# A change to a kernel

A Trainium2 kernel in raw Bass. Each change is traced through the code before it is run; then its result is given, and at the end why.

## The inputs

From the reference program:

~~~python
kernel_name = 'mk_decoder_preln_d1_seqx_r4_fce3a7'
~~~

The reference program's inputs, by name, type and shape:

~~~text
x: float32 [4, 512, 512]
ctx_1024: float32 [4, 512, 256]
L0_attn_g_norm: float32 [512]
L0_attn_Wq: float32 [512, 2048]
L0_attn_Wkv: float32 [512, 256]
L0_attn_Wout: float32 [2048, 512]
L0_attn_g_out: float32 [512]
L0_xattn_in_proj_w: float32 [512, 256]
L0_xattn_conv_w: float32 [512, 4]
L0_xattn_conv_b: float32 [512]
L0_xattn_x_proj_w: float32 [48, 512]
L0_xattn_dt_proj_w: float32 [512, 16]
L0_xattn_dt_proj_b: float32 [512]
L0_xattn_A_log: float32 [512, 16]
L0_xattn_D: float32 [512]
L0_ffn_gate_weight: float32 [32, 512]
L0_ffn_gate_up_proj: float32 [32, 384, 512]
L0_ffn_down_proj: float32 [32, 512, 192]
L0_ffn_layer_alpha: float32 []
~~~

## The kernel

This version passes the check below. Parts that the changes do not touch are left out, as marked.

~~~python
from contextlib import ExitStack
import numpy as np
import concourse.bass as bass
from concourse import mybir
F32 = mybir.dt.float32
F32R = mybir.dt.float32r
I32 = mybir.dt.int32
U32 = mybir.dt.uint32
ALU = mybir.AluOpType
ACT = mybir.ActivationFunctionType
AX = mybir.AxisListType.X
P = 128
NB, T, D = 4, 512, 512
TT, KT = T // P, D // P
H, DH = 16, 128
G = H // 4
GROUP = 4 * DH
DM, DI, DS, DC, DR = 256, 512, 16, 4, 16
ET, MT = DI // P, DM // P
XD = DR + 2 * DS
NE, INTER, TOPK, TAU = 32, 192, 8, 0.05
NTOK = NB * T
CAP = NTOK
MIN_BLK = 2
QUAD = 4
LIST_COLS = NE + 1
# ... lines 27 to 33 stand in the diff
N_RAW, N_SPLIT = 4, 4
W_PARTS = ((0, W_EXP * 3 // 10), (W_EXP * 3 // 10, W_EXP))
# ... lines 36 to 45 left out
C_ID, C_TRI, C_ONE = 0, P, 2 * P
C_BASE, C_REV, C_TOK = 3 * P, 3 * P + NE, 3 * P + 2 * NE
C_BLK = C_TOK + NB * TT
C_ROW, C_ADD = C_BLK + 2, C_BLK + 4
# ... lines 50 to 55 stand in the diff
    def __init__(self, jobs, norms, job0, norm0, step0):
        self.jobs, self.norms, self.job0, self.norm0, self.step0, self.steps = jobs, norms, job0, norm0, step0, 0
# ... lines 58 to 66 left out
def constants():
# ... lines 68 to 73 left out
    c[:, C_REV:C_REV + NE] = NE - np.arange(NE)[None, :]
    c[:, C_TOK:C_BLK] = p[:, None] + P * np.arange(NB * TT)[None, :]
    blk = p[:, None] + P * np.arange(2)[None, :]
# ... lines 77 to 83 stand in the diff
    with ctx:
        def sb(name, shape, dt=F32):
            return ctx.enter_context(nc.sbuf_tensor(name, shape, dt))
        def sem(name):
# ... lines 88 to 94 stand in the diff
        wq_dram = dram("wq_dram", [G, P, 2, KT, GROUP])
        lists = dram("lists", [LIST_ROWS, LIST_COLS])
        xf_dram = dram("xf_dram", [NTOK, D])
# ... lines 98 to 100 left out
        entry = sb("entry", [P, TT, LIST_COLS])
        slot = sb("slot", [P, TT, 8], I32)
        carry = sb("carry", [P, NE])
        row_n = sb("row_n", [P, NE])
        const = sb("const", [P, C_ALL])
        ident, tri, ones = const[:, C_ID:C_ID + P], const[:, C_TRI:C_TRI + P], const[:, C_ONE:C_ONE + P]
        stage_a = ExitStack()
        def sb(name, shape, dt=F32):
            return stage_a.enter_context(nc.sbuf_tensor(name, shape, dt))
# ... lines 110 to 115 stand in the diff
        g_norm = sb("g_norm", [P, KT])
        g_out = sb("g_out", [P, D])
        conv_w = sb("conv_w", [P, ET, DC])
        conv_b = sb("conv_b", [P, ET])
        dt_b = sb("dt_b", [P, ET])
# ... lines 121 to 150 stand in the diff
        wq_raw = o_t[:].rearrange("p h t -> p (h t)").rearrange("p (k n) -> p k n", k=KT)
        wkv_raw = b_bc[:].rearrange("p i t -> p (i t)").rearrange("p (k n) -> p k n", k=KT)
# ... lines 153 to 173 left out
        def sb(name, shape, dt=F32):
            return ctx.enter_context(nc.sbuf_tensor(name, shape, dt))
        w_raw = sb("w_raw", [P, N_RAW, W_EXP])
# ... lines 177 to 185 stand in the diff
        ht_lo = sb("ht_lo", [P, P], F32R)
        y_ring = sb("y_ring", [P, QUAD, D])
        nb_i, nb_f, cum_f, before_f = sb("nb_i", [P, NE], I32), sb("nb_f", [P, NE]), sb("cum_f", [P, NE]), sb("before_f", [P, NE])
# ... lines 189 to 191 left out
        tab = sb("tab", [P, T_LAST + 1], I32)
        blocks = sb("blocks", [1, 6 * P], I32)
        S = {n: sem(n) for n in """
            w_in_sb x_in xfirst_in ctx_in bc_written bc_in0 bc_in1 wkv_in wq_in wq_out0 wq_out1 wq_out2 wq_out3 wq_in0 wq_in1 wout_in0 wout_in1 wout_in2 wout_in3 x2_out
            inp_ps xT_ps kv_ps kT_ps qp_ps qT_ps s_ps pv_ps oT_ps xd_ps dt_ps wout_used op_ps yT_ps fT_ps lg_ps rank_ps
            neg_a_ok act_step rs_ln rs_seed xpad_ok xnT_ok ksq_ok v_ok kT_ok wqhi_ok wkvhi_ok u_ok xd_ok dt_ev sp_e sp_ln qss_ok qT_ok
            exp_ok dA_ok oT_ok sz_ok fT_ok rexp_ok
# ... lines 199 to 209 stand in the diff
        INPUTS_IN_LAST_GROUP = {1: DS - 3}
        block = ctx.enter_context(nc.Block())
        def wait_apart(eng, semaphore, value):
            if isinstance(value, int):
                eng.wait_ge(semaphore, value)
                return
            count = eng.to_reg(value)
            eng.wait_ge(S["w_in_sb"], 16 * N_W)
            eng.wait_ge(semaphore, count)
# ... lines 219 to 227 stand in the diff
            row(NB - 1, row_places(NB - 1, True), True)
        def gate_up_w(w, e):
            return w[:, bass.ds(e % N_SPLIT, 1), 0:GU_COLS].rearrange("p o (k n) -> p (o k) n", k=KT)
        def down_w(w, e):
            return w[:, bass.ds(e % N_SPLIT, 1), GU_COLS:].rearrange("p o (r d) -> p (o r) d", r=2)
        def part_w(w, e, part, ring):
            return w[:, bass.ds(e % ring, 1), W_PARTS[part][0]:W_PARTS[part][1]].rearrange("p o n -> p (o n)")
        @block.sync
        def _(sp):
            def load_ctx(r):
                sp.dma_start(ctx_t[:], a["ctx_t"][bass.ds(r * DM, DM), :].rearrange("(m p) l -> p m l", p=P)).then_inc(S["ctx_in"], 16)
                sp.dma_start(w_in, a["w_in_t"].rearrange("(m p) e -> p m e", p=P)).then_inc(S["ctx_in"], 16)
# ... lines 240 to 290 left out
            def row(b, at, last):
# ... lines 292 to 312 left out
                sp.dma_start(out[bass.ds(b * T, T), :].rearrange("(t p) d -> p t d", p=P), x_sb[:]).then_inc(S["x2_out"], 16)
                wait_apart(sp, S["xf_ok"], b * TT + TT)
                sp.dma_start(xf_dram[bass.ds(b * T, T), :].rearrange("(t p) d -> p t d", p=P), xf[:]).then_inc(S["xf_out"], 16)
                if not last:
# ... lines 317 to 340 stand in the diff
        def _(pe):
            def transpose(out, src):
                return pe.transpose(out, src, ident)
            pe.wait_ge(S["w_in_sb"], 16 * N_W)
            def norm_transposes(r, first, ks):
# ... lines 346 to 351 left out
                for k in ks:
                    if k >= 2:
                        pe.wait_ge(S["xlo_ok"], r * KT + k - 1)
                    for t in range(TT):
                        mm = transpose(bank_q[k % 2][:, t * P:(t + 1) * P], norm[:, t, k * P:(k + 1) * P])
                    mm.then_inc(S["xT_ps"], 1)
            def scan_input(r, first, e):
# ... lines 359 to 363 left out
                for m in range(MT):
                    mm = pe.matmul(bank_q[e % 2][:], w_in[:, m, e * P:(e + 1) * P], ctx_t[:, m, :], start=(m == 0), stop=(m == MT - 1))
                mm.then_inc(S["inp_ps"], 1)
            def keys_values(r, first):
# ... lines 368 to 373 left out
                for t in range(TT):
                    tile = slice(t * P, (t + 1) * P)
                    dst = bank_t[t // 2][:, (t % 2) * 2 * DH:(t % 2 + 1) * 2 * DH]
                    for k in range(KT):
                        pe.matmul(dst, xn_hi[:, k, tile], wkv_hi[:, k, :], start=(k == 0), stop=False)
                        pe.matmul(dst, xn_hi[:, k, tile], wkv_lo[:, k, :], start=False, stop=False)
                        mm = pe.matmul(dst, xn_lo[:, k, tile], wkv_hi[:, k, :], start=False, stop=(k == KT - 1))
                    mm.then_inc(S["kv_ps"], 1)
            def scan_params(r, first):
# ... lines 383 to 386 left out
                for e in range(ET):
                    mm = pe.matmul(bank_t[1][0:XD, :], w_x[:, e, :], state[:, e, :], start=(e == 0), stop=(e == ET - 1))
# ... lines 389 to 509 left out
            def logits(b):
# ... lines 511 to 518 left out
                for t in range(TT):
                    for k in range(KT):
                        mm = pe.matmul(bank_o[0][:, t * NE:(t + 1) * NE], end_s[:, k, t * P:(t + 1) * P], w_gate[:, k, :], start=(k == 0), stop=(k == KT - 1))
                mm.then_inc(S["lg_ps"], 1)
            def ranks(b, last):
# ... lines 524 to 528 left out
                for t in range(TT - 1):
                    mm = pe.matmul(bank_t[0][:, (t + 1) * NE:TT * NE], ones, r["act"][:, t:t + 1, :].to_broadcast([P, TT - 1 - t, NE]),
# ... lines 531 to 545 left out
            def row(b, at, last):
# ... lines 547 to 580 left out
                if not last:
# ... lines 582 to 585 left out
                    pe.wait_ge(S["lgs_ok"], b + 1)
# ... lines 587 to 595 stand in the diff
                mm = pe.matmul(row, cols_f[:, i:i + 1], ident, start=True, stop=True)
            mm.then_inc(S["rows_ps"], 1)
# ... lines 598 to 613 stand in the diff
                for k in range(2):
                    mm = transpose(ht_bank[:, k * P:(k + 1) * P], h_sb[:, k * P:(k + 1) * P])
                mm.then_inc(S["ht_ps"], 1)
            def down(blk, e):
                hi, lo = down_w(w_hi, e), down_w(w_lo, e)
                pe.wait_ge(S["htlo_ok"], blk * 2 + 2)
                pe.wait_ge(S["yb_ok"], blk)
                pe.matmul(y_bank[:], ht_hi[:, 0:P], hi[:, 0, :], start=True, stop=False)
                pe.matmul(y_bank[:], ht_hi[:, 0:P], lo[:, 0, :], start=False, stop=False)
                pe.matmul(y_bank[:], ht_lo[:], hi[:, 0, :], start=False, stop=False)
# ... lines 624 to 646 stand in the diff
            quad(last_quad, True)
        @block.scalar
        def _(act):
            def rs_seed(job, src, scale, eps, w=4):
                act.activation(rs_l[:, 0:w], src, ACT.Ln, scale=scale, bias=eps).then_inc(S["rs_ln"], 1)
                act.wait_ge(S["rs_ln"], job + 1)
                act.activation(rs_y[:, 0:w], rs_l[:, 0:w], ACT.Exp, scale=-0.5).then_inc(S["rs_seed"], 1)
# ... lines 654 to 725 left out
            def decays(r, n):
                act.wait_ge(S["scan_ok"], r * DS + n)
                for e in range(ET):
                    act.activation(dA3[:, e, 1:], delta[:, e, 1:], ACT.Exp,
                                   scale=neg_a[:, bass.ds(n, 1), e:e + 1].rearrange("p a c -> p (a c)")).then_inc(S["dA_ok"], 1)
# ... lines 731 to 733 left out
            def head(r, h, group, j, last_group, at):
# ... lines 735 to 738 left out
                def divide():
                    act.wait_ge(S["oT_ps"], r * H + h)
                    for t in range(TT):
                        act.wait_ge(S["den_ok"], r * H * 2 + h * 2 + (t // 2 + 1))
                        act.activation(o_s[:, t, :], bank_o[t // 2][:, (t % 2) * (DH + 1):(t % 2) * (DH + 1) + DH], ACT.Copy,
                                       scale=den[:, t:t + 1]).then_inc(S["o_ok"], 1)
# ... lines 745 to 765 left out
                if j == 0:
                    act.wait_ge(S["slot_ok"], r)
                act.wait_ge(S["oT_ps"], r * H + h + 1)
                act.activation(o_t[:, bass.ds(h, 1), :].rearrange("p a t -> p (a t)"), bank_t[1][:], ACT.Copy).then_inc(S["oT_ok"], 1)
# ... lines 770 to 773 left out
                elif j in INPUTS_IN_LAST_GROUP:
                    decays(r, INPUTS_IN_LAST_GROUP[j])
# ... lines 776 to 785 stand in the diff
            act.wait_ge(S["w_in_sb"], 16 * N_W)
            act.activation(neg_a[:], neg_a[:], ACT.Exp).then_inc(S["act_step"], 1)
            act.wait_ge(S["act_step"], 1)
            act.activation(neg_a[:], neg_a[:], ACT.Identity, scale=-1.0).then_inc(S["neg_a_ok"], 1)
# ... lines 790 to 794 left out
            act.activation(wkv_hi[:], wkv_raw, ACT.Copy).then_inc(S["wkvhi_ok"], 1)
# ... lines 796 to 815 left out
            def row(b, at, last):
# ... lines 817 to 827 left out
                if last:
# ... lines 829 to 835 stand in the diff
                    scan_u(b + 1)
# ... lines 837 to 846 left out
                for t in range(TT):
                    act.activation(end_s[:, t, :], x_sb[:, t, :], ACT.Silu, scale=rs_r[:, t:t + 1], bias=z_bias[:, t:t + 1]).then_inc(S["sz_ok"], 1)
# ... lines 849 to 854 left out
                for k in range(KT):
                    act.wait_ge(S["fT_ps"], b * KT + k + 1)
                    act.activation(end_s[:, k, :], bank_o[k % 2][:], ACT.Copy).then_inc(S["fT_ok"], 1)
# ... lines 858 to 863 left out
                if not last:
                    q_transposed(b + 1, 0, 0)
# ... lines 866 to 878 stand in the diff
            def ht(blk):
# ... lines 880 to 901 stand in the diff
                if loads:
                    act.wait_ge(S["wlo_ok"], e * 2 + 2)
                    load_part(e + 4, 0)
# ... lines 905 to 911 stand in the diff
                    split(e + 3, 1)
                if loads:
# ... lines 914 to 920 stand in the diff
            expert(NE - 4, True, False)
# ... lines 922 to 925 left out
        def _(dve):
            chain = S["chain"]
            def newton(job, src, scale, eps, w=4):
                n = job * 4
                dve.wait_ge(S["rs_seed"], job + 1)
                dve.tensor_scalar(rs_x[:, 0:w], src, scale, eps, ALU.mult, ALU.add).then_inc(S["nw"], 1)
# ... lines 932 to 954 left out
                def link(ins, apart=False, wait=True):
                    at.steps += 1
                    ins.then_inc(chain, 1)
                    if not wait:
                        return
                    if apart:
                        wait_apart(dve, chain, at.step0 + at.steps)
                    else:
                        dve.wait_ge(chain, at.step0 + at.steps)
# ... lines 964 to 1038 left out
            def head(r, h, group, j, last_group, at):
# ... lines 1040 to 1067 left out
                if not last_group:
                    state_input(r, h + 1, ((j + 1) % 2, group * 2 + (j + 1) // 2))
# ... lines 1070 to 1075 stand in the diff
            dve.wait_ge(S["w_in_sb"], 16 * N_W)
            convolution(0, link)
            norm_lo(0, range(2))
            dve.wait_ge(S["wkvhi_ok"], 1)
            dve.tensor_tensor(wkv_lo[:], wkv_raw, wkv_hi[:].bitcast(F32), ALU.subtract).then_inc(S["wkvlo_ok"], 1)
# ... lines 1081 to 1096 left out
            def row(b, at, last):
# ... lines 1098 to 1106 left out
                for n in range(DS - 2, DS):
                    state_input(b, n, (n % 2, n // 2))
# ... lines 1109 to 1114 stand in the diff
                    for t in range(2):
                        q_norm(b + 1, 0, t, at.job(f"q{t}"))
                    deltas(b + 1, link)
                    k_rest(b + 1)
                norm_stats(at, "o", lambda t: (bank_o + bank_s)[t][:], ready=lambda t: dve.wait_ge(S["op_ps"], b * TT + t + 1))
                for t in range(TT):
                    dve.scalar_tensor_tensor(out=end_s[:, t, :], in0=(bank_o + bank_s)[t][:], scalar=mv[:, t, 0:1], in1=g_out[:],
                                             op0=ALU.subtract, op1=ALU.mult).then_inc(S["on_ok"], 1)
                dve.wait_ge(S["x_in"], b * 16 + 16)
                for t in range(TT):
                    dve.wait_ge(S["on_ok"], b * TT + t + 1)
                    dve.scalar_tensor_tensor(out=x_sb[:, t, :], in0=end_s[:, t, :], scalar=rs_r[:, t:t + 1], in1=x_sb[:, t, :],
                                             op0=ALU.mult, op1=ALU.add).then_inc(S["x1_ok"], 1)
# ... lines 1128 to 1134 left out
                for t in range(TT):
                    dve.wait_ge(S["yT_ps"], b * TT + t + 1)
                    dve.tensor_tensor(x_sb[:, t, :], x_sb[:, t, :], bank_s[t % 2][:], ALU.add).then_inc(S["x2_ok"], 1)
                norm_stats(at, "f", lambda t: x_sb[:, t, :], ready=lambda t: dve.wait_ge(S["x2_ok"], b * TT + t + 1))
# ... lines 1139 to 1145 stand in the diff
                    q_norm(b + 1, 0, 3, at.job("q3"))
                wide = lambda t: t[:].unsqueeze(2).to_broadcast([P, TT, NE])
                exp_row = lambda c: const[:, c:c + NE].unsqueeze(1).to_broadcast([P, TT, NE])
                tt, ts = dve.tensor_tensor, dve.tensor_scalar
                red = lambda dst, src, op, wait=True: link(dve.tensor_reduce(r1[dst][:].unsqueeze(2), src, AX, op), wait=wait)
# ... lines 1151 to 1153 left out
                tt(r["lg"][:], logits, wide(r1["mx"]), ALU.subtract).then_inc(S["lgs_ok"], 1)
# ... lines 1155 to 1198 left out
                ts(slot[:], s8[:], -1.0, float(BIG), ALU.mult, ALU.add).then_inc(S["slot_ok"], 1)
                dve.wait_ge(S["slot_ok"], b + 1)
                link(dve.tensor_reduce(row_n[:].unsqueeze(2), r["act"][:].rearrange("p t e -> p e t"), AX, ALU.add))
                tt(carry[:], carry[:], row_n[:], ALU.add).then_inc(S["carry_ok"], 1)
# ... lines 1203 to 1216 stand in the diff
            dve.wait_ge(S["cnt_ps"], 1)
            step(dve.tensor_scalar(nb_i[:], counts, float((MIN_BLK - 1) * P + 1), float(P - 1), ALU.max, ALU.add))
# ... lines 1219 to 1233 left out
            step(dve.tensor_tensor(cols_f[:, 0:2], at_f[:], const[:, C_ROW:C_ADD], ALU.add))
            step(dve.tensor_tensor(past_f[:], each_blk(before_f), blk_no, ALU.is_equal))
# ... lines 1236 to 1254 stand in the diff
                dve.tensor_tensor(h_sb[:, 0:P], silu_g[:, 0:P], gu_bank[:, INTER:INTER + P], ALU.mult).then_inc(S["h_ok"], 1)
                twice = lambda t: t.unsqueeze(1).to_broadcast([P, 2, half])
                dve.tensor_tensor(h_sb[:, P:].rearrange("p (o c) -> p o c", o=2), twice(silu_g[:, P:]), twice(gu_bank[:, INTER + P:2 * INTER]),
                                  ALU.mult).then_inc(S["h_ok"], 1)
            def ht(blk):
                half = P // 2
# ... lines 1261 to 1293 stand in the diff
            expert(NE - 1, False, True)
        @block.gpsimd
        def _(pool):
# ... lines 1297 to 1301 left out
            def send(t, k, sent):
                pool.indirect_dma_start(out=lists, out_offset=bass.IndirectOffsetOnAxis(ap=slot[:, t, k:k + 1].bitcast(U32), axis=0),
                                        in_=entry[:, t, :], in_offset=None, bounds_check=LIST_ROWS - 1, oob_is_err=False).then_inc(sent, 16)
# ... lines 1305 to 1324 left out
            def send_last(ks):
                for k in ks:
                    for t in range(TT):
                        send(t, k, S[f"sent{k}"])
            def get(r):
                pool.indirect_dma_start(out=x_blk[:, r, :], out_offset=None, in_=xf_dram,
                                        in_offset=bass.IndirectOffsetOnAxis(ap=get_ids[:, r:r + 1].bitcast(U32), axis=0),
                                        bounds_check=NTOK - 1, oob_is_err=False).then_inc(S[f"blk_in{r}"], 16)
# ... lines 1333 to 1362 stand in the diff
    gu = gate_up.transpose(0, 2, 1).reshape(NE, KT, P, 2 * INTER).transpose(0, 2, 1, 3).reshape(NE, P, GU_COLS)
# ... lines 1364 to 1391 left out
~~~

## The check

Each version is built for the chip and then run in the instruction-level simulator with its race detector on. The run must end, and the outputs must be finite and agree with the reference within bounds. A version can fail by a data race, a semaphore race, a deadlock, NaN or inf, wrong values, a read of memory that it has not written, or a refusal by the build. The simulator fills memory that was never written with NaN and refuses most reads of bytes that still belong to an earlier tile. The race detector takes semaphore waits and drains, with what follows from them, as order. Queue order serves between TensorE's matmuls and transposes, except in the row-tile case below; on another engine it does not order a compute instruction's write after an earlier compute instruction's read, whatever the distance. It also counts as data races, when nothing orders them, two engines on one PSUM bank and 32-partition quadrant, reads included; two matmuls from different row tiles of one tiling mode into one bank and quadrant; and two Pool instructions in which different Q7 cores both read or both write the same 16 partitions, the cores being counted from each operand's start partition. A wait on an engine's compute instruction covers its earlier compute instructions. Most reads of SBUF or PSUM bytes last written under another tensor's name are refused, padding included.

## Change 1, to the kernel above

~~~diff
--- before.py
+++ after.py
@@ -27,7 +27,7 @@
 LIST_ROWS = (NE + 1) * CAP
 BIG = 1 << 17
 SENT = TT * TOPK * 16
-T_MORE, T_BEFORE, T_LAST = 0, NE, 2 * NE
+T_MORE, T_LAST = 0, NE
 B_ROW, B_LANDED, B_EXPERT = 0, 2 * P, 4 * P
 GU_COLS = KT * 2 * INTER
 W_EXP = GU_COLS + 2 * D
@@ -50,6 +50,7 @@
 C_ALL = C_ADD + 2
 PADS = CAP // P
 EXP_BLK = NTOK // P + QUAD - 1
+N_META = 2 * QUAD
 MAX_BLK = (NTOK * TOPK // P + MIN_BLK * NE + QUAD - 1) // QUAD * QUAD
 ADDED0 = 3 * 16
 class Places:
@@ -77,7 +78,8 @@
     c[:, C_BLK:C_ROW] = blk
     c[:, C_ROW:C_ADD] = blk * P
     c[:, C_ADD:C_ALL] = ADDED0 + 16 * ((blk + 1) // 2 - 1)
-    c[:, C_ALL + NE::LIST_COLS] = NTOK + (p[:, None] * PADS + np.arange(PADS)[None, :]) % P
+    tokens = NTOK + (p[:, None] * PADS + np.arange(PADS)[None, :]) % P
+    c[:, C_ALL + NE::LIST_COLS] = tokens.astype(np.int32).view(np.float32)
     return c
 def decoder_layer(nc, a):
     ctx = ExitStack()
@@ -88,7 +90,8 @@
             return ctx.enter_context(nc.semaphore(name))
         def dram(name, shape):
             return nc.dram_tensor(name, shape, F32, kind="Internal").ap()
-        bank = [ctx.enter_context(nc.psum_tensor(f"bank{i}", [P, 512], F32)) for i in range(8)]
+        pair = ctx.enter_context(nc.psum_tensor("pair", [P, 2, 512], F32))
+        bank = [pair[:, i, :] for i in range(2)] + [ctx.enter_context(nc.psum_tensor(f"bank{i}", [P, 512], F32)) for i in range(2, 8)]
         bank_q, bank_s, bank_o, bank_t = bank[0:2], bank[2:4], bank[4:6], bank[6:8]
         bank_qT = [bank_t[0], bank_q[0], bank_t[0], bank_q[1]]
         bc_dram = dram("bc_dram", [NB, 2 * DS, T])
@@ -110,6 +113,30 @@
         wq = sb("wq", [P, 2, KT, GROUP], F32R)
         wkv_hi, wkv_lo = sb("wkv_hi", [P, KT, 2 * DH], F32R), sb("wkv_lo", [P, KT, 2 * DH], F32R)
         xn_hi, xn_lo = sb("xn_hi", [P, KT, T], F32R), sb("xn_lo", [P, KT, T], F32R)
+        k_t = sb("k_t", [P, T])
+        k_hi, k_lo = sb("k_hi", [P, T], F32R), sb("k_lo", [P, T], F32R)
+        q_s = sb("q_s", [P, TT, 4, DH])
+        q_t = sb("q_t", [P, 2, T])
+        q_hi, q_lo = sb("q_hi", [P, 2, T], F32R), sb("q_lo", [P, 2, T], F32R)
+        probs = sb("probs", [P, KT, T])
+        delta = sb("delta", [P, ET, T])
+        du = sb("du", [P, ET, T])
+        decay = sb("decay", [P, ET * (T + DC - 1)])
+        x_pad = decay[:, :].rearrange("p (e t) -> p e t", e=ET)
+        dA = decay[:, 0:ET * T]
+        dA3 = dA.rearrange("p (e t) -> p e t", e=ET)
+        dbu = sb("dbu", [P, ET, T])
+        b_bc = sb("b_bc", [P, 2, T])
+        c_bc = sb("c_bc", [P, 2, T])
+        v_aug = sb("v_aug", [P, TT, DH + 1])
+        o_s = sb("o_s", [P, TT, DH])
+        k_n = o_s
+        x_dbl = sb("x_dbl", [XD, T])
+        junk = sb("junk", [P, 4, DH], mybir.dt.bfloat16)
+        wout = sb("wout", [P, 4, D])
+        o_t = sb("o_t", [P, H, T])
+        y = sb("y", [P, ET, T])
+        state = sb("state", [P, ET, T])
         w_x = sb("w_x", [P, ET, XD])
         w_dt = sb("w_dt", [DR, DI])
         w_gate = sb("w_gate", [P, KT, NE])
@@ -121,30 +148,6 @@
         d_skip = sb("d_skip", [P, ET])
         neg_a = sb("neg_a", [P, DS, ET])
         alpha = sb("alpha", [P, 1])
-        k_t = sb("k_t", [P, T])
-        k_hi, k_lo = sb("k_hi", [P, T], F32R), sb("k_lo", [P, T], F32R)
-        v_aug = sb("v_aug", [P, TT, DH + 1])
-        q_s = sb("q_s", [P, TT, 4, DH])
-        q_t = sb("q_t", [P, 2, T])
-        q_hi, q_lo = sb("q_hi", [P, 2, T], F32R), sb("q_lo", [P, 2, T], F32R)
-        probs = sb("probs", [P, KT, T])
-        o_s = sb("o_s", [P, TT, DH])
-        k_n = o_s
-        o_t = sb("o_t", [P, H, T])
-        wout = sb("wout", [P, 4, D])
-        delta = sb("delta", [P, ET, T])
-        du = sb("du", [P, ET, T])
-        y = sb("y", [P, ET, T])
-        decay = sb("decay", [P, ET * (T + DC - 1)])
-        x_pad = decay[:, :].rearrange("p (e t) -> p e t", e=ET)
-        dA = decay[:, 0:ET * T]
-        dA3 = dA.rearrange("p (e t) -> p e t", e=ET)
-        dbu = sb("dbu", [P, ET, T])
-        state = sb("state", [P, ET, T])
-        b_bc = sb("b_bc", [P, 2, T])
-        c_bc = sb("c_bc", [P, 2, T])
-        x_dbl = sb("x_dbl", [XD, T])
-        junk = sb("junk", [P, 4, DH], mybir.dt.bfloat16)
         norm = probs
         x_first = q_s[:].rearrange("p t j d -> p t (j d)")
         ctx_t, w_in = q_t, xf[:, 0:MT, :]
@@ -177,9 +180,9 @@
         w_hi = sb("w_hi", [P, N_SPLIT, W_EXP], F32R)
         w_lo = sb("w_lo", [P, N_SPLIT, W_EXP], F32R)
         x_blk = sb("x_blk", [P, QUAD, D])
-        meta = sb("meta", [P, MAX_BLK + EXP_BLK + QUAD + 1, LIST_COLS])
+        meta = sb("meta", [P, N_META, NE])
         get_ids, add_ids = sb("get_ids", [P, QUAD], I32), sb("add_ids", [P, QUAD], I32)
-        xt_hi, xt_lo = sb("xt_hi", [P, KT, P], F32R), sb("xt_lo", [P, KT, P], F32R)
+        xt_hi, xt_lo = sb("xt_hi", [P, 2, KT, P], F32R), sb("xt_lo", [P, 2, KT, P], F32R)
         silu_g = sb("silu_g", [P, INTER])
         h_sb = sb("h_sb", [P, 2 * P])
         ht_hi = sb("ht_hi", [P, 2 * P], F32R)
@@ -199,11 +202,11 @@
             dve_step bn_ok ag_ok nw ln_a ln_x wqlo_ok wkvlo_ok xlo_ok klo_ok qlo_ok conv_ok kn_ok q_ok scan_ok bc_free o_ok on_ok x1_ok zr_ok ys_ok x2_ok xf_ok dbu_ok den_ok y_ok chain
             lgs_ok act_ok slot_ok
             lists_in xf_out sent sent0 sent1 sent2 sent3 sent4 sent5 sent6 sent7
-            w_in meta_in blk_in0 blk_in1 blk_in2 blk_in3
+            w_in0 w_in1 get_in0 get_in1 get_in2 get_in3 add_in0 add_in1 add_in2 add_in3 blk_in0 blk_in1 blk_in2 blk_in3
             cnt_ps xt_ps gu_ps ht_ps y_ps
             whi_ok xthi_ok silu_ok hthi_ok yb_ok
             cnt_step blank_ok tab_ok cols_ok rows_ps rows_ok wlo_ok xtlo_ok h_ok htlo_ok
-            carry_ok ids_ok added0 added1
+            carry_ok added0 added1
             """.split()}
         N_W = 12
         STATES_IN_LAST_GROUP = {0: DS - 4, 2: DS - 3}
@@ -219,9 +222,8 @@
         def wq_stored(eng):
             for g in range(G):
                 eng.wait_ge(S[f"wq_out{g}"], 2 * 16)
-        def span(eng, e):
-            return (eng.value_load(tab[0:1, bass.ds(e, 1)], min_val=MIN_BLK - 1, max_val=EXP_BLK - 1),
-                    eng.value_load(tab[0:1, bass.ds(e + T_BEFORE, 1)], min_val=0, max_val=MAX_BLK))
+        def more_blocks(eng, e):
+            return eng.value_load(tab[0:1, bass.ds(e + T_MORE, 1)], min_val=MIN_BLK - 1, max_val=EXP_BLK - 1)
         def each_row(eng, row):
             with eng.Fori(0, NB - 1) as b:
                 row(b, row_places(b, False), False)
@@ -317,24 +319,42 @@
                     wait_apart(sp, S["x2_out"], b * 16 + 16)
                     load_x(b + 1)
             each_row(sp, row)
-            def load_quad(q):
-                rows = [sp.value_load(blocks[0:1, bass.ds(q * QUAD + (B_ROW + i), 1)], min_val=0, max_val=LIST_ROWS - P) for i in range(QUAD)]
-                if not (isinstance(q, int) and q == 0):
-                    wait_apart(sp, S["meta_in"], q * (QUAD * 16))
-                for i in range(QUAD):
-                    sp.dma_start(meta[:, bass.ds(q * QUAD + i, 1), :].rearrange("p o c -> p (o c)"), lists[bass.ds(rows[i], P), :]).then_inc(S["meta_in"], 16)
+            def list_row(q, r):
+                return sp.value_load(blocks[0:1, bass.ds(q * QUAD + (B_ROW + r), 1)], min_val=0, max_val=LIST_ROWS - P)
+            def load_get(q, r, row):
+                sp.dma_start(meta[:, bass.ds((q * QUAD + r) % N_META, 1), :].rearrange("p o c -> p (o c)"), lists[bass.ds(row, P), 0:NE]).then_inc(S[f"get_in{r}"], 16)
+                sp.dma_start(get_ids[:, r:r + 1], lists[bass.ds(row, P), NE:].bitcast(I32), allow_slow_non_contiguous=True).then_inc(S[f"get_in{r}"], 16)
+            def load_add(r, row):
+                sp.dma_start(add_ids[:, r:r + 1], lists[bass.ds(row, P), NE:].bitcast(I32), allow_slow_non_contiguous=True).then_inc(S[f"add_in{r}"], 16)
             sp.wait_ge(S["rows_ok"], 2)
             last_quad = sp.value_load(tab[0:1, T_LAST:T_LAST + 1], min_val=NE * MIN_BLK // QUAD - 1, max_val=MAX_BLK // QUAD - 1)
             sp.wait_ge(S["sent"], (NB - 1) * SENT)
-            early = TOPK * MIN_BLK // QUAD
-            for q in range(early):
-                for k in range(QUAD // MIN_BLK * q, QUAD // MIN_BLK * (q + 1)):
-                    sp.wait_ge(S[f"sent{k}"], TT * 16)
+            def load_quad(q, early=False):
+                for r in range(QUAD):
+                    if early and r % MIN_BLK == 0:
+                        sp.wait_ge(S[f"sent{(q * QUAD + r) // MIN_BLK}"], TT * 16)
+                    row = list_row(q, r)
+                    first = early and q == 0
+                    if not first:
+                        wait_apart(sp, S[f"blk_in{r}"], q * 16)
+                    load_get(q, r, row)
+                    if first:
+                        load_add(r, row)
+                    elif not (early and q == 1 and r < QUAD - 1):
+                        behind = (r + 1) % QUAD
+                        aq = q if r == QUAD - 1 else q - 1
+                        row = list_row(aq, behind)
+                        wait_apart(sp, S[f"added{behind % 2}"], aq * 32 + (ADDED0 + (behind // 2 - 1) * 16))
+                        load_add(behind, row)
+            for q in range(TOPK * MIN_BLK // QUAD):
+                load_quad(q, True)
+            with sp.Fori(TOPK * MIN_BLK // QUAD, last_quad + 2) as q:
                 load_quad(q)
-            with sp.Fori(early, last_quad + 2) as q:
-                load_quad(q)
-            wait_apart(sp, S["meta_in"], last_quad * (QUAD * 16) + 2 * QUAD * 16)
-            sp.wait_ge(S["w_in"], NE * 2 * 16)
+            for r in range(QUAD):
+                wait_apart(sp, S[f"get_in{r}"], last_quad * 32 + 64)
+                wait_apart(sp, S[f"add_in{r}"], last_quad * 16 + (32 if r == 0 else 16))
+            for part in range(2):
+                sp.wait_ge(S[f"w_in{part}"], NE * 16)
             sp.wait_ge(S["x2_out"], NB * 16)
             sp.wait_ge(S["xf_out"], NB * 16)
         @block.tensor
@@ -587,9 +607,9 @@
                     weighted_values(b + 1, 0)
                 ranks(b, last)
             each_row(pe, row)
-            xt_bank, gu_bank, ht_bank, y_bank = bank_q[0], bank_s[0], bank_s[1], bank_o[0]
+            gu_bank, ht_bank, y_bank = bank_s[0], bank_s[1], bank_o[0]
             pe.wait_ge(S["carry_ok"], NB)
-            pe.matmul(bank_q[1][:, 0:NE], ones, carry[:], start=True, stop=True).then_inc(S["cnt_ps"], 1)
+            pe.matmul(ht_bank[:, 0:NE], ones, carry[:], start=True, stop=True).then_inc(S["cnt_ps"], 1)
             pe.wait_ge(S["cols_ok"], 1)
             for i in range(6):
                 row = bank_t[1][0:1, i * P:(i + 1) * P] if i < 4 else bank_t[0][0:1, (i - 4) * P:(i - 3) * P]
@@ -598,16 +618,16 @@
             def xt(q, r):
                 wait_apart(pe, S[f"blk_in{r}"], q * 16 + 16)
                 for k in range(KT):
-                    mm = transpose(xt_bank[:, k * P:(k + 1) * P], x_blk[:, r, k * P:(k + 1) * P])
+                    mm = transpose(pair[:, r % 2, k * P:(k + 1) * P], x_blk[:, r, k * P:(k + 1) * P])
                 mm.then_inc(S["xt_ps"], 1)
-            def gate_up(blk, e):
+            def gate_up(blk, e, parity):
                 hi, lo = gate_up_w(w_hi, e), gate_up_w(w_lo, e)
                 pe.wait_ge(S["wlo_ok"], e * 2 + 2)
                 pe.wait_ge(S["xtlo_ok"], blk + 1)
                 for k in range(KT):
-                    pe.matmul(gu_bank[:, 0:2 * INTER], xt_hi[:, k, :], hi[:, k, :], start=(k == 0), stop=False)
-                    pe.matmul(gu_bank[:, 0:2 * INTER], xt_hi[:, k, :], lo[:, k, :], start=False, stop=False)
-                    mm = pe.matmul(gu_bank[:, 0:2 * INTER], xt_lo[:, k, :], hi[:, k, :], start=False, stop=(k == KT - 1))
+                    pe.matmul(gu_bank[:, 0:2 * INTER], xt_hi[:, parity, k, :], hi[:, k, :], start=(k == 0), stop=False)
+                    pe.matmul(gu_bank[:, 0:2 * INTER], xt_hi[:, parity, k, :], lo[:, k, :], start=False, stop=False)
+                    mm = pe.matmul(gu_bank[:, 0:2 * INTER], xt_lo[:, parity, k, :], hi[:, k, :], start=False, stop=(k == KT - 1))
                 mm.then_inc(S["gu_ps"], 1)
             def ht(blk):
                 pe.wait_ge(S["h_ok"], blk * 2 + 2)
@@ -624,23 +644,34 @@
                 pe.matmul(y_bank[:], ht_hi[:, P:], hi[:, 1, :], start=False, stop=False)
                 pe.matmul(y_bank[:], ht_hi[0:P // 2, P:], lo[0:P // 2, 1, :], start=False, stop=True).then_inc(S["y_ps"], 1)
             def quad(q, last):
-                es = [pe.value_load(blocks[0:1, bass.ds(q * QUAD + (B_EXPERT + i), 1)], min_val=0, max_val=NE - 1) for i in range(QUAD + 1)]
+                es = [pe.snap(e_now, min_val=0, max_val=NE - 1), pe.snap(e_next, min_val=0, max_val=NE - 1)]
                 for r in range(QUAD):
                     blk = q * QUAD + r
                     ends = last and r == QUAD - 1
                     if not ends:
-                        gate_up(blk + 1, es[r + 1])
-                        xt(q + (r + 2) // QUAD, (r + 2) % QUAD)
+                        gate_up(blk + 1, es[r + 1], (r + 1) % 2)
+                        xt(q + (r + 3) // QUAD, (r + 3) % QUAD)
+                    wait_apart(pe, S[f"added{r % 2}"], q * 32 + (ADDED0 + (r // 2 - 1) * 16))
                     down(blk, es[r])
                     if not ends:
+                        es.append(expert_of(q, r + 2))
                         ht(blk + 1)
+                if not last:
+                    pe.reg_mov(e_now, es[QUAD])
+                    pe.reg_mov(e_next, es[QUAD + 1])
+            def expert_of(q, r):
+                return pe.value_load(blocks[0:1, bass.ds(q * QUAD + (B_EXPERT + r), 1)], min_val=0, max_val=NE - 1)
             pe.wait_ge(S["tab_ok"], 1)
             pe.wait_ge(S["rows_ok"], 2)
             last_quad = pe.value_load(tab[0:1, T_LAST:T_LAST + 1], min_val=NE * MIN_BLK // QUAD - 1, max_val=MAX_BLK // QUAD - 1)
-            first = pe.value_load(blocks[0:1, B_EXPERT:B_EXPERT + 1], min_val=0, max_val=NE - 1)
+            e_now, e_next = pe.alloc_register("e_now"), pe.alloc_register("e_next")
+            first = expert_of(0, 0)
+            pe.reg_mov(e_now, first)
+            pe.reg_mov(e_next, expert_of(0, 1))
             xt(0, 0)
-            gate_up(0, first)
+            gate_up(0, first, 0)
             xt(0, 1)
+            xt(0, 2)
             ht(0)
             with pe.Fori(0, last_quad) as q:
                 quad(q, False)
@@ -776,10 +807,11 @@
                 if not last_group and j == 0:
                     scaled(0)
             def load_part(e, part):
-                if not (isinstance(e, int) and e + part == 0):
-                    act.wait_ge(S["w_in"], (e * 2 + part) * 16)
                 act.dma_start(part_w(w_raw, e, part, N_RAW),
-                              a["w_exp"][bass.ds(e, 1), :, W_PARTS[part][0]:W_PARTS[part][1]].rearrange("o p n -> (o p) n")).then_inc(S["w_in"], 16)
+                              a["w_exp"][bass.ds(e, 1), :, W_PARTS[part][0]:W_PARTS[part][1]].rearrange("o p n -> (o p) n")).then_inc(S[f"w_in{part}"], 16)
+            def split(e, part):
+                act.wait_ge(S[f"w_in{part}"], e * 16 + 16)
+                act.activation(part_w(w_hi, e, part, N_SPLIT), part_w(w_raw, e, part, N_RAW), ACT.Copy).then_inc(S["whi_ok"], 1)
             at = first_places()
             norm_seed(at, "ln1")
             norm_seed(at, "ln2")
@@ -829,7 +861,12 @@
                     act.wait_ge(S["qp_ps"], NB * H)
                     for e in range(4):
                         for part in range(2):
+                            if e > 0:
+                                act.wait_ge(S[f"w_in{part}"], e * 16)
                             load_part(e, part)
+                    for e in range(3):
+                        for part in range(2):
+                            split(e, part)
                 if not last:
                     keys_values(b + 1, at)
                     scan_input(b + 1)
@@ -866,13 +903,11 @@
                     q_transposed(b + 1, 0, 2)
                     exps(b + 1, 0)
             each_row(act, row)
-            xt_bank, gu_bank, ht_bank, y_bank = bank_q[0], bank_s[0], bank_s[1], bank_o[0]
-            def split(e, part):
-                act.wait_ge(S["w_in"], (e * 2 + part + 1) * 16)
-                act.activation(part_w(w_hi, e, part, N_SPLIT), part_w(w_raw, e, part, N_RAW), ACT.Copy).then_inc(S["whi_ok"], 1)
+            gu_bank, ht_bank, y_bank = bank_s[0], bank_s[1], bank_o[0]
             def xt(blk):
-                act.wait_ge(S["xt_ps"], blk + 1)
-                act.activation(xt_hi[:], xt_bank[:].rearrange("p (k t) -> p k t", k=KT), ACT.Copy).then_inc(S["xthi_ok"], 1)
+                wait_apart(act, S["xt_ps"], blk + 1)
+                act.activation(xt_hi[:, bass.ds(blk % 2, 1)].rearrange("p o k t -> p (o k t)"), pair[:, bass.ds(blk % 2, 1), :].rearrange("p o n -> p (o n)"),
+                               ACT.Copy).then_inc(S["xthi_ok"], 1)
             def silu(blk):
                 act.wait_ge(S["gu_ps"], blk + 1)
                 act.activation(silu_g[:], gu_bank[:, 0:INTER], ACT.Silu).then_inc(S["silu_ok"], 1)
@@ -880,22 +915,19 @@
                 act.wait_ge(S["ht_ps"], blk + 1)
                 act.activation(ht_hi[:], ht_bank[:, 0:2 * P], ACT.Copy).then_inc(S["hthi_ok"], 1)
             def weigh(blk, e):
-                wait_apart(act, S["added0"], (blk // 2) * 16 + (ADDED0 - 16))
-                wait_apart(act, S["added1"], ((blk + 1) // 2) * 16 + (ADDED0 - 32))
-                act.activation(add_ids[:, bass.ds(blk % QUAD, 1)], meta[:, bass.ds(blk, 1), NE:].rearrange("p o c -> p (o c)"), ACT.Copy)
                 wait_apart(act, S["y_ps"], blk + 1)
                 act.activation(y_ring[:, bass.ds(blk % QUAD, 1), :].rearrange("p o d -> p (o d)"), y_bank[:], ACT.Copy,
-                               scale=meta[:, bass.ds(blk, 1), bass.ds(e, 1)].rearrange("p o c -> p (o c)")).then_inc(S["yb_ok"], 1)
-            act.wait_ge(S["slot_ok"], NB)
-            for e in range(3):
-                for part in range(2):
-                    split(e, part)
+                               scale=meta[:, bass.ds(blk % N_META, 1), bass.ds(e, 1)].rearrange("p o c -> p (o c)")).then_inc(S["yb_ok"], 1)
             act.wait_ge(S["tab_ok"], 1)
+            more_now, blk_now = act.alloc_register("more_now"), act.alloc_register("blk_now")
+            act.reg_mov(more_now, more_blocks(act, 0))
+            act.reg_mov(blk_now, 0)
             xt(0)
             silu(0)
             xt(1)
+            xt(2)
             def expert(e, splits, loads, last=False):
-                more, c = span(act, e)
+                more, c = act.snap(more_now, min_val=MIN_BLK - 1, max_val=EXP_BLK - 1), act.snap(blk_now, min_val=0, max_val=MAX_BLK)
                 ht(c)
                 if splits:
                     split(e + 3, 0)
@@ -905,7 +937,7 @@
                 with act.Fori(0, more) as k:
                     blk = c + k
                     silu(blk + 1)
-                    xt(blk + 2)
+                    xt(blk + 3)
                     weigh(blk, e)
                     ht(blk + 1)
                 if splits:
@@ -914,7 +946,9 @@
                     load_part(e + 4, 1)
                 if not last:
                     silu(c + more + 1)
-                    xt(c + more + 2)
+                    xt(c + more + 3)
+                    act.reg_mov(more_now, more_blocks(act, e + 1))
+                    act.reg_mov(blk_now, c + more + 1)
                 weigh(c + more, e)
             with act.Fori(0, NE - 4) as e:
                 expert(e, True, True)
@@ -1070,6 +1104,10 @@
                 elif j in INPUTS_IN_LAST_GROUP:
                     n = INPUTS_IN_LAST_GROUP[j]
                     state_input(r, n, (n % 2, n // 2))
+            def split(e, part):
+                dve.wait_ge(S["whi_ok"], e * 2 + (part + 1))
+                dve.tensor_tensor(part_w(w_lo, e, part, N_SPLIT), part_w(w_raw, e, part, N_RAW), part_w(w_hi, e, part, N_SPLIT).bitcast(F32),
+                                  ALU.subtract).then_inc(S["wlo_ok"], 1)
             at = first_places()
             link = linked(at)
             first_norms(0, at)
@@ -1109,6 +1147,11 @@
                     state_scan(b, n)
                     state_product(b, n, n % 2)
                     state_sum(b, n)
+                if last:
+                    dve.wait_ge(S["oT_ok"], NB * H)
+                    for e in range(2):
+                        for part in range(2):
+                            split(e, part)
                 if not last:
                     keys(b + 1, at)
                     convolution(b + 1, link)
@@ -1139,7 +1182,7 @@
                 for t in range(TT):
                     apply(t, xf[:, t, :], x_sb[:, t, :]).then_inc(S["xf_ok"], 1)
                 wait_apart(dve, S["sent"], b * SENT)
-                link(dve.tensor_copy(entry[:, :, NE:], const[:, bass.ds(b * TT + C_TOK, TT)].unsqueeze(2)))
+                link(dve.tensor_copy(entry[:, :, NE:].bitcast(I32), const[:, bass.ds(b * TT + C_TOK, TT)].unsqueeze(2)))
                 if not last:
                     skip(b + 1)
                     state_input(b + 1, 0, (0, 0))
@@ -1203,14 +1246,14 @@
                 dve.wait_ge(S["carry_ok"], b + 1)
                 assert last or at.steps == ROW_STEPS, at.steps
             each_row(dve, row)
-            xt_bank, gu_bank, ht_bank = bank_q[0], bank_s[0], bank_s[1]
+            gu_bank, ht_bank = bank_s[0], bank_s[1]
             steps = [0]
             def step(ins):
                 steps[0] += 1
                 ins.then_inc(S["cnt_step"], 1)
                 dve.wait_ge(S["cnt_step"], steps[0])
             dve.memset(x_blk[:], 0.0).then_inc(S["blank_ok"], 1)
-            counts = bank_q[1][:, 0:NE]
+            counts = ht_bank[:, 0:NE]
             last_nb, last_cum = nb_f[:, NE - 1:NE], cum_f[:, NE - 1:NE]
             each_blk = lambda v: v[:].unsqueeze(1).to_broadcast([P, 2, NE])
             blk_no = const[:, C_BLK:C_ROW].unsqueeze(2).to_broadcast([P, 2, NE])
@@ -1236,19 +1279,16 @@
             step(dve.tensor_reduce(at_f[:].unsqueeze(2), past_f[:], AX, ALU.add))
             dve.scalar_tensor_tensor(out=cols_f[:, 2:4], in0=at_f[:], scalar=16.0, in1=const[:, C_ADD:C_ALL], op0=ALU.mult, op1=ALU.add).then_inc(S["cols_ok"], 1)
             step(dve.tensor_scalar(tab[:, T_MORE:T_MORE + NE], nb_f[:], -1.0, None, ALU.add))
-            step(dve.tensor_copy(tab[:, T_BEFORE:T_BEFORE + NE], before_f[:]))
             dve.tensor_scalar(tab[:, T_LAST:], last_cum, 1.0 / QUAD, -1.0, ALU.mult, ALU.add).then_inc(S["tab_ok"], 1)
             dve.wait_ge(S["tab_ok"], 1)
             dve.wait_ge(S["rows_ps"], 1)
             dve.tensor_copy(blocks[:, 0:4 * P], bank_t[1][0:1, :]).then_inc(S["rows_ok"], 1)
             dve.tensor_copy(blocks[:, 4 * P:], bank_t[0][0:1, 0:2 * P]).then_inc(S["rows_ok"], 1)
-            def split(e, part):
-                dve.wait_ge(S["whi_ok"], e * 2 + (part + 1))
-                dve.tensor_tensor(part_w(w_lo, e, part, N_SPLIT), part_w(w_raw, e, part, N_RAW), part_w(w_hi, e, part, N_SPLIT).bitcast(F32),
-                                  ALU.subtract).then_inc(S["wlo_ok"], 1)
             def xt(blk):
-                dve.wait_ge(S["xthi_ok"], blk + 1)
-                dve.tensor_tensor(xt_lo[:], xt_bank[:].rearrange("p (k t) -> p k t", k=KT), xt_hi[:].bitcast(F32), ALU.subtract).then_inc(S["xtlo_ok"], 1)
+                wait_apart(dve, S["xthi_ok"], blk + 1)
+                flat = lambda x: x[:, bass.ds(blk % 2, 1)].rearrange("p o k t -> p (o k t)")
+                dve.tensor_tensor(flat(xt_lo), pair[:, bass.ds(blk % 2, 1), :].rearrange("p o n -> p (o n)"), flat(xt_hi).bitcast(F32),
+                                  ALU.subtract).then_inc(S["xtlo_ok"], 1)
             def hidden(blk):
                 half = P // 2
                 dve.wait_ge(S["silu_ok"], blk + 1)
@@ -1261,33 +1301,30 @@
                 dve.wait_ge(S["hthi_ok"], blk + 1)
                 dve.tensor_tensor(ht_lo[:], ht_bank[:, 0:P], ht_hi[:, 0:P].bitcast(F32), ALU.subtract).then_inc(S["htlo_ok"], 1)
                 dve.tensor_tensor(ht_hi[half:, P:], ht_bank[half:, P:2 * P], ht_hi[half:, P:].bitcast(F32), ALU.subtract).then_inc(S["htlo_ok"], 1)
-                next_ids(blk)
-            def next_ids(blk):
-                wait_apart(dve, S["meta_in"], (blk // QUAD) * (QUAD * 16) + 2 * QUAD * 16)
-                dve.tensor_copy(get_ids[:, bass.ds(blk % QUAD, 1)], meta[:, bass.ds(blk + QUAD, 1), NE:].rearrange("p o c -> p (o c)")).then_inc(S["ids_ok"], 1)
-            for e in range(2):
-                for part in range(2):
-                    split(e, part)
-            dve.wait_ge(S["meta_in"], QUAD * 16)
-            dve.tensor_copy(get_ids[:], meta[:, 0:QUAD, NE:].rearrange("p o c -> p (o c)")).then_inc(S["ids_ok"], 1)
+            more_now, blk_now = dve.alloc_register("more_now"), dve.alloc_register("blk_now")
+            dve.reg_mov(more_now, more_blocks(dve, 0))
+            dve.reg_mov(blk_now, 0)
             xt(0)
             hidden(0)
             xt(1)
+            xt(2)
             def expert(e, splits, last=False):
-                more, c = span(dve, e)
+                more, c = dve.snap(more_now, min_val=MIN_BLK - 1, max_val=EXP_BLK - 1), dve.snap(blk_now, min_val=0, max_val=MAX_BLK)
                 ht(c)
                 if splits:
                     split(e + 2, 0)
                 with dve.Fori(0, more) as k:
                     blk = c + k
                     hidden(blk + 1)
-                    xt(blk + 2)
+                    xt(blk + 3)
                     ht(blk + 1)
                 if splits:
                     split(e + 2, 1)
                 if not last:
                     hidden(c + more + 1)
-                    xt(c + more + 2)
+                    xt(c + more + 3)
+                    dve.reg_mov(more_now, more_blocks(dve, e + 1))
+                    dve.reg_mov(blk_now, c + more + 1)
             with dve.Fori(0, NE - 2) as e:
                 expert(e, True)
             expert(NE - 2, False)
@@ -1333,30 +1370,52 @@
             def add(r):
                 pool.indirect_dma_start(out=out, out_offset=bass.IndirectOffsetOnAxis(ap=add_ids[:, r:r + 1].bitcast(U32), axis=0),
                                         in_=y_ring[:, r, :], in_offset=None, compute_op=ALU.add).then_inc(S[f"added{r % 2}"], 16)
-            wait_apart(pool, S["slot_ok"], NB)
+            def get_next(q, r):
+                far = r + QUAD + 2
+                fq, fr = far // QUAD, far % QUAD
+                wait_apart(pool, S[f"get_in{fr}"], q * 32 + (fq * 32 + 32))
+                wait_apart(pool, S["xt_ps"], q * QUAD + (far - QUAD + 1))
+                get(fr)
+            def add_next(q, r):
+                landed = pool.value_load(blocks[0:1, bass.ds(q * QUAD + (B_LANDED + r), 1)], min_val=ADDED0 - 16, max_val=ADDED0 + MAX_BLK * 8)
+                wait_apart(pool, S[f"add_in{r}"], q * 16 + 16)
+                wait_apart(pool, S[f"added{r % 2}"], q * 32 + (ADDED0 + (r // 2) * 16))
+                wait_apart(pool, S[f"added{(r + 1) % 2}"], landed)
+                wait_apart(pool, S["yb_ok"], q * QUAD + (r + 1))
+                add(r)
+            pool.wait_ge(S["slot_ok"], NB)
             send_last(range(0, 2))
             pool.wait_ge(S["xf_out"], NB * 16)
             pool.wait_ge(S["blank_ok"], 1)
-            send_last(range(2, 4))
-            pool.wait_ge(S["ids_ok"], 1)
+            pool.wait_ge(S["rows_ok"], 2)
+            for r in range(2):
+                pool.wait_ge(S[f"get_in{r}"], 32)
+                get(r)
+            send_last(range(2, 3))
+            for r in range(2, QUAD):
+                pool.wait_ge(S[f"get_in{r}"], 32)
+                get(r)
+            send_last(range(3, 4))
+            for r in range(2):
+                get_next(-1, r + 2)
+            last_quad = pool.value_load(tab[0:1, T_LAST:T_LAST + 1], min_val=NE * MIN_BLK // QUAD - 1, max_val=MAX_BLK // QUAD - 1)
+            pool.wait_ge(S["x2_out"], NB * 16)
+            for q in range(2):
+                for r in range(QUAD):
+                    if r % 2 == 0 and q * 2 + r // 2 + 3 in range(4, TOPK):
+                        k = q * 2 + r // 2 + 3
+                        send_last(range(k, k + 1))
+                    get_next(q, r)
+                    add_next(q, r)
+            send_last(range(TOPK - 1, TOPK))
+            with pool.Fori(2, last_quad) as q:
+                for r in range(QUAD):
+                    get_next(q, r)
+                    add_next(q, r)
             for r in range(QUAD):
-                get(r)
-                send_last(range(TOPK // 2 + r, TOPK // 2 + r + 1))
-            pool.wait_ge(S["rows_ok"], 2)
-            pool.wait_ge(S["x2_out"], NB * 16)
-            last_quad = pool.value_load(tab[0:1, T_LAST:T_LAST + 1], min_val=NE * MIN_BLK // QUAD - 1, max_val=MAX_BLK // QUAD - 1)
-            with pool.Fori(0, last_quad + 1) as q:
-                for r in range(QUAD):
-                    blk = q * QUAD + r
-                    wait_apart(pool, S["ids_ok"], blk + 2)
-                    get(r)
-                    landed = pool.value_load(blocks[0:1, bass.ds(blk + B_LANDED, 1)], min_val=ADDED0 - 16, max_val=ADDED0 + MAX_BLK * 8)
-                    wait_apart(pool, S[f"added{r % 2}"], q * 32 + (ADDED0 + r // 2 * 16))
-                    wait_apart(pool, S[f"added{(r + 1) % 2}"], landed)
-                    wait_apart(pool, S["yb_ok"], blk + 1)
-                    add(r)
+                add_next(last_quad, r)
             for r in range(QUAD):
-                wait_apart(pool, S[f"blk_in{r}"], last_quad * 16 + 32)
+                wait_apart(pool, S[f"blk_in{r}"], last_quad * 16 + (32 if r < 2 else 16))
             for parity in range(2):
                 wait_apart(pool, S[f"added{parity}"], last_quad * 32 + (ADDED0 + 32))
 def expert_weights(gate_up, down):
~~~

### Trace

1. The diff in order.
 - Constants: `T_BEFORE` is dropped and `T_LAST = NE`; `N_META = 8`. The blank token ids are stored as int32 bits.
 - PSUM: `pair` [P,2,512] replaces bank0 and bank1.
 - SBUF: stage_a tensors are reordered; `meta` becomes [P,8,NE]; `xt_hi/xt_lo` become [P,2,KT,P].
 - Semaphores: `w_in` becomes `w_in0/1`; `meta_in` becomes `get_in0..3` and `add_in0..3`; `ids_ok` is removed.
 - SP: `load_quad` loads meta rows, `get_ids` and `add_ids` directly by DMA.
 - PE: counts go to `ht_bank`; `xt` runs three blocks ahead; `down` gains an `added` wait; experts are carried in registers.
 - ACT: the splits of experts 0..2 move into the last row; `xt` is double buffered; `more_now/blk_now` are registers.
 - DVE: splits for experts 0 and 1 move into the last row; `next_ids` is removed; the token copy writes through an I32 bitcast.
 - Pool: `get_next`, `add_next`, and a new interleaving with `send_last`.

2. PSUM. `pair` takes 4 KiB, two banks, and six more banks make eight. `transpose(pair[:, r % 2, ...])` covers 128 fp32 columns in one bank. `pair[:, bass.ds(blk % 2, 1), :]` as a read has one 512-column row. Counts now sit in `ht_bank` = bank 3: PE writes it after `carry_ok` >= NB. Its earlier reader is DVE's x2 add on `bank_s[t % 2]`, which precedes `carry_ok` on DVE. The next writer of bank 3 is `ht(0)`, behind `h_ok` 2, raised by DVE after its reads of counts. Ordered.

3. xt pipeline, PE side. PE issues xt(0), gate_up(0), xt(1), xt(2), ht(0). xt(2) writes pair bank 0, which ACT and DVE read for block 0. gate_up(0) waits `xtlo_ok` >= 1, and DVE's xt(0) waits `xthi_ok` 1. Closed. In quad: gate_up(blk+1) waits `xtlo_ok` blk+2, then xt(blk+3) writes the bank of blk+1, whose readers are finished. For blk 0 that is xt(3) in bank 1. While xt(2) writes bank 0, ACT could read only bank 1.

4. xt_hi reuse. ACT xt(blk+3) writes slot (blk+1)%2, read by gate_up(blk+1). It waits `xt_ps` blk+4, incremented by PE after gate_up(blk+1); TensorE completes matmuls in order. DVE's read of xt_hi slot blk+1 set `xtlo_ok` blk+2, which gate_up awaited. For xt(2): `xt_ps` 3 follows gate_up(0). Closed.

5. The tail of the xt sequence. With N blocks, PE issues three initial xt plus N-1 in quads, so N+2 in all. ACT performs xt(0..2), then in each expert `more` inside the loop and one in `if not last`. The total is 3 + (N-1). `silu` totals N. DVE matches. No missing increment.

6. Gets. The last xt is blk N+1, so block rows 0..N+1 must be gotten. `get_next(-1, 2)`: far = 8, fq = 2, fr = 0?
 Computing again: r argument is `r + 2` = 2, so far = 2+4+2 = 8, and q = -1 gives block 4. It waits get_in0 >= -32 + 96 = 64 and xt_ps >= -4 + 5 = 1. The second gives block 5, with get_in1 64 and xt_ps 2. Then get_next(0,0) has far 6: get_in2 >= 64, xt_ps >= 3. Right: x_blk slot 2 is freed by xt(2). The loop to last_quad-1 covers block up to (last_quad-1)*4+3+6 = 4*last_quad+5 = N+1. The final waits give blk_in r<2: last_quad*16+32. Correct.

7. SP versus Pool. For quad q, SP's row r waits `blk_in{r}` >= q*16, then overwrites get_ids slot r and meta slot (4q+r)%8. blk_in at q*16 means get of quad q-1 is done, so get_ids is free. The meta slot was last used by block 4(q-2)+r in ACT's `weigh`. blk_in of block 4(q-1)+r follows Pool waiting xt_ps >= 4(q-2)+r+1, which says only that xt(4(q-2)+r) has run. Is `weigh` of 4(q-2)+r done by then? The preceding SP rows also matter. For q=2, r=0: meta slot 0, block 0. SP waits blk_in0 >= 32, the get of block 4, needing xt_ps >= 1. Meanwhile `weigh(0)` may not have run.

8. The other waits on SP's path before that point. In quad 1 r=3: q==1, early, r=3 is not < 3, so the branch runs: behind = 0, aq = 1, and it waits `added0` >= 32 + 48 - 16 = 64. added0 starts at ADDED0 = 48, presumably from three increments in the omitted lines; 64 means the first add0-type scatter, block 0, landed. That add awaited `yb_ok` 1, so weigh(0) is done. Then q=2, r=0 loads meta slot 0. Closed. At q=2, r=0 afterwards: behind = 1, aq = 1, waits added1 >= 32+48-16 = 64. added1's base must be read from add_next: q=0, r=1 waits added1 >= 48 + 0, so its base is 48 and 64 means block 1 added. q=2, r=1 then overwrites meta slot 1. Closed. r=1: behind 2, aq 1, added0 >= 32+48 = 80, block 2 added; next slot 2. r=2: behind 3, added1 >= 80, block 3 added; then slot 3. r=3: behind 0, aq 2, added0 >= 64+48-16 = 96, block 4; then quad 3 slot 4. Closed throughout.

9. Is the added base really 48 in both? The old kernel's act waits used `(blk//2)*16 + ADDED0 - 16` for added0 and Pool waited `ADDED0 + r//2*16` for both parities. The base is unchanged, and its producers are not printed.

10. add_ids reuse. Block 4 into slot 0 waits block 0 added (64). Slot 1 at aq=1 waits added1 64. add_in counts: early q=0 gives one each; then slot 0 at q=1 r=3. add_next(1,0) waits add_in0 >= 32. Final slot 0 count: quads q=1..last_quad+1 each add one, plus one, totalling last_quad+2 → last_quad*16+32. Slots 1..3: from q=2 to last_quad+1, plus one, last_quad+1 → last_quad*16+16. Matches. get_in: last_quad+2 quads times 32. Matches.

11. Deadlock check. SP q=1 r=0 waits sent2 through `early`: (4+0)//2 = 2. q=2: sent4; q=3: sent6. Pool sends 0,1, gets 0..1, send 2, gets 2..3, send 3, get 4, 5. get 4 needs get_in0 64: sent2 and blk_in0 16. get 5 needs get_in1 64. Then get_next(0,0) is preceded by k = 3 (not in 4..7), so no send; it needs get_in2 64, sent3, available. add_next(0,0); get_next(0,1): get_in3 64. SP q=1 r=3 loads get first, then waits added0 64. Block 0's add is already issued. q=0 r=2: k=4 sent, then get block 8: get_in0 >= 96, requiring SP q=2 r=0: sent4, blk_in0 32, and that block 0 was added. Met. get block 9 needs get_in1 96: after SP's r=0 tail wait on added1 64, block 1, already issued. get block 10 (q=1,r=0): k=5 sent; get_in2 96 needs sent5, blk_in2 32, and SP r=1's wait added0 80, block 2, issued. Block 11 likewise. q=1,r=2: k=6, get block 12: sent6, SP q=2 r=3 waits added0 96, block 4, issued. Block 13 gets the same. Then send 7, q=2: block 14 needs sent7. Closed. Initial: get_in0 32 needs sent0 and rows_ok, which needs DVE and PE, neither awaiting gets. `blk_in` for q=1: 16. Closed.

12. New PE wait in `down`: blk 0: added0 >= 48-16 = 32; blk 1: added1 >= 32; blk 2: added0 >= 48; blk 4: 64, block 0 added. It protects y_ring slot blk%4, written by ACT after y_ps. weigh(4) follows y_ps 5, so block 0's read of y_ring is covered. weigh's read of meta: who proves the DMA landed for ACT? blk_in{r} → PE xt → y_ps. Pool's get of block n waited get_in with both DMAs; PE waited blk_in. The chain covers it transitively.

13. Semaphore race question. get_in{r} is raised by two DMAs per quad; waits are at multiples of 32 only, and the next quad's DMA is issued after blk_in. Single partial values are never awaited. `w_in{part}`: load e waits e*16 first, so one is in flight; split waits e*16+16. Steady: `load_part(e+4,0)` follows split(e+3,0), which awaited (e+4)*16. Closed. added parity: Pool waits the previous of its parity before adding.
 `blk_in`: the get of block 4 is issued after get_in0 64, itself after SP saw blk_in0 16. Closed.

14. Last-row splits. w_raw, w_hi, w_lo lie in memory that stage_a also used. Loads into w_raw occur after `qp_ps` NB*H, as before; the new split writes to w_hi (and DVE to w_lo) happen in the last row instead of after `slot_ok` NB. The reorder of stage_a puts big early-dead tensors under these. Sizes: W_EXP = 1536+1024 = 2560, wait: GU_COLS = 4*384 = 1536, so 10,240 bytes per expert; each of w_raw, w_hi, w_lo is 40,960 bytes, 122,880 in all. From stage_a's base: wq 16,384; wkv pair 8,192; xn pair 16,384; k_t, k_hi, k_lo 6,144; q_s 8,192; q_t 4,096; q_hi/lo 8,192; probs 8,192; delta 8,192; du 8,192; decay 8,240; dbu 8,192; b_bc, c_bc 8,192. That is 116,784, then v_aug 2,064, o_s 2,048, x_dbl 2,048, junk 1,024: 123,968. So 122,880 ends within junk or before wout, if nothing precedes wq.

15. Liveness. w_raw [0,40960) covers wq, wkv and xn: dead after the last Q projection. w_hi [40960,81920) covers k_t 40960–47104, q_s to 55296, q_t to 59392, q_hi/lo to 67584, probs to 75776, delta to 83968. w_lo [81920,122880) covers delta's tail, du, decay, dbu, b_bc, c_bc, v_aug, o_s, x_dbl. ACT splits experts 0..2 into slots 0..2 of w_hi: [40960,71680), reaching the k, q and probs[0:3 rows]. These are written in ACT's last-row `if last`, whose place relative to heads is in left-out lines; `qp_ps` NB*H alone does not cover the last scores reading q_hi. The preceding lines 817-827 normally contain the head groups on ACT, whose `oT_ok` increment for the last head follows `oT_ps`, after every score and weighted value. DVE's split waits `oT_ok` NB*H, placed after the state scans, writing w_lo slots 0..1 [81920,102400): delta tail, du, decay start. On DVE the scan/product/sum precede. ACT's decays read delta and precede dA_ok awaited by DVE's scan. In the last row `skip(b + 1)` is absent. `y` and `state` stand past wout.
 `norm = probs` in the last row is not used without a next row. PE's readers of delta and du are none printed.

16. DVE same-engine hazard: split writes over decay after reading it in state_scan. Its `whi_ok` wait comes from ACT, and ACT's split depends on PE. Does any wait cover DVE's own last scan reads? state_sum is chained in unseen lines, and `oT_ok` NB*H does not obviously cover them. state_product reads state and c_bc; state_scan reads decay and dbu, and the product must await the scan result, so decay reads are covered. In the last row du is read only by state_input, consumed by scan. dbu lies at [108784..], beyond 102400. Closed on printed dataflow.

17. Token ids. `entry[:, :, NE:].bitcast(I32)` from F32 const converts to int32 bits; DMA moves bytes. The blank rows are int32 bits viewed as small denormal floats; `isfinite` is true, and they pass through const only by DMA if the const region past C_ALL is sent straight. add_ids for pads are NTOK and above; `add` carries no bounds_check change. get with bounds NTOK-1 skips and x_blk was memset under `blank_ok`. Closed.

18. DMA `lists[bass.ds(row, P), NE:]` is a 4-byte-per-row transfer with the flag given. `lists[..., 0:NE]` into [P,32] matches. meta rows for unwritten list areas: lists are prefilled. Register `value_load` indices: expert_of(q, r+2) at r=3 reads q*4+5 within 256.

19. Forecast weighing. The counts, registers and pipelines all balance. The riskiest new access is the early split into w_hi and w_lo over stage_a storage, held by `oT_ok` NB*H and the dataflow before it; the exact line placement is not printed. The second is meta slot reuse, closed by SP's `added` wait. A pass is the likeliest forecast, with a data race in the overlay as the residual risk.

Verdict before the run: it passes the check (chance of passing: 70 in 100).

### Result

The version passed the check. It also gave the right result on a Trainium2 chip.

## Why change 1 passed

A near version failed with a semaphore race:

~~~text
SemaphoreRace: The program ends on core 0 but no engine of the core is ordered after these semaphore increments. Wait for each on core 0 before the program ends (a plain Pool drain also waits for Pool's own DMAs):
  semaphore $207 get_in3: SP (I-1172) (incremented it to 560), SP (I-1177) (incremented it to 576)
  semaphore $208 add_in0: SP (I-1199) (incremented it to 288)
~~~

From that version to this one:

~~~diff
--- before.py
+++ after.py
@@ -351,4 +351,7 @@
             with sp.Fori(TOPK * MIN_BLK // QUAD, last_quad + 2) as q:
                 load_quad(q)
+            for r in range(QUAD):
+                wait_apart(sp, S[f"get_in{r}"], last_quad * 32 + 64)
+                wait_apart(sp, S[f"add_in{r}"], last_quad * 16 + (32 if r == 0 else 16))
             for part in range(2):
                 sp.wait_ge(S[f"w_in{part}"], NE * 16)
~~~

The easiest break is the unused lookahead on SP. `sp.Fori(..., last_quad + 2)` loads quads through `last_quad + 1`, but Pool gets no row for r = 2 or 3 of that last quad, and its last add is `add_next(last_quad, r)`.

The near version's counts fit `last_quad` = 16: `get_in3` ends at 16*32+64 = 576 (560 is its first half) and `add_in0` at 16*16+32 = 288. These are the final row's two get loads and its add load. No consumer awaits them.

The added SP loop waits for exactly these totals, so every increment is ordered before the program ends. The rule comes from the message: some engine must be ordered after each such DMA increment.

Only three DMAs were named, likely because Pool's `add_in3` wait in `add_next(last_quad, 3)` reaches the load at r = 2 of the last quad. In the checker that wait then covers SP's earlier loads here, `get_in2` included. The Trainium skill's DMA page says completion is not FIFO per issuing engine, so such a cover does not hold for every pair of DMAs. The added loop waits on all eight semaphores and does not lean on it.

Inside the loop, reuse of `meta` and `add_ids` is held by SP's `added` waits, and reuse of `get_ids` by `blk_in`.

The trace in hindsight. The forecast was right. Step 10 decided it: it recounted `get_in` and `add_in` against the final waits. It never stated that these increments must be awaited before the program ends.

Step 14, "ends within junk or before wout", holds only in its second half: by its own sizes 122,880 falls in `x_dbl` (120,896 to 122,944), before `junk`. Step 15, "probs[0:3 rows]", is false: [40960,71680) reaches 4,096 bytes into `probs` (from 67,584), which is two of its four rows of 2,048 bytes. Step 15, "decay start", is false: all of `decay` (92,160 to 100,400) lies in the two slots. Step 16, "dbu lies at [108784..]", "beyond 102400", is false: `dbu` is about 100,400 to 108,600, so about 2,000 bytes overlap.

Steps 9, 14, 15, 16 and 17 leaned on left-out lines or guesses. The pass settles the overlay doubt for these inputs.

To carry over. When a loop prefetches past its last consumer and its DMAs use per-slot semaphores, count each semaphore's final value and check that some engine waits for it before the program ends.
